# A change to a kernel

A Trainium2 kernel in Tile for eight cores. Each change is traced through the code before it is run; then its result is given, and at the end why.

## The inputs

From the reference program:

~~~python
kernel_name = 'mk_seq_preln_d2_jaxref_r4_888953'
~~~

The reference program's inputs, by name, type and shape, before any split over the cores:

~~~text
L0_attn_x: bfloat16 [8, 512, 256]
L0_attn_wq: bfloat16 [64, 256]
L0_attn_wk: bfloat16 [64, 256]
L0_attn_wv: bfloat16 [64, 256]
L0_attn_wo: bfloat16 [256, 64]
L0_ffn_gate_w: bfloat16 [8, 256]
L0_ffn_wg: bfloat16 [8, 256, 352]
L0_ffn_wu: bfloat16 [8, 256, 352]
L0_ffn_wd: bfloat16 [8, 352, 256]
L0_ffn_swg: bfloat16 [256, 704]
L0_ffn_swu: bfloat16 [256, 704]
L0_ffn_swd: bfloat16 [704, 256]
L1_attn_Wq: bfloat16 [256, 256]
L1_attn_bq: bfloat16 [256]
L1_attn_Wk: bfloat16 [256, 256]
L1_attn_bk: bfloat16 [256]
L1_attn_Wv: bfloat16 [256, 256]
L1_attn_bv: bfloat16 [256]
L1_attn_Wp: bfloat16 [256, 256]
L1_attn_bp: bfloat16 [256]
L1_ffn_W1: bfloat16 [8, 256, 1024]
L1_ffn_W2: bfloat16 [8, 1024, 256]
L1_ffn_Wg: bfloat16 [256, 8]
L1_ffn_bg: bfloat16 [8]
~~~

## The kernel

This version passes the check below. Parts that the changes do not touch are left out, as marked.

~~~python
import math
from contextlib import ExitStack
import concourse.bass as bass
import concourse.tile as tile
from concourse import mybir
BF = mybir.dt.bfloat16
F32 = mybir.dt.float32
I16 = mybir.dt.int16
ACT = mybir.ActivationFunctionType
ALU = mybir.AluOpType
AX = mybir.AxisListType
# ... lines 12 to 17 stand in the diff
def kernel(tc, ins, outs):
    with ExitStack() as stack:
        _body(tc, ins, outs, stack)
def _body(tc, ins, outs, stack):
    nc = tc.nc
    out = outs[0]
    V, S, G, T = nc.vector, nc.scalar, nc.gpsimd, nc.tensor
    H = (0, 1)
    const = stack.enter_context(tc.sbuf_pool(name="const", bufs=1))
    wts = stack.enter_context(tc.sbuf_pool(name="wts", bufs=1))
    work = stack.enter_context(tc.sbuf_pool(name="work", bufs=1))
    ps = stack.enter_context(tc.psum_pool(name="ps", bufs=2))
    psg = stack.enter_context(tc.psum_pool(name="psg", bufs=4))
    psa = stack.enter_context(tc.psum_pool(name="psa", bufs=2))
    stack.enter_context(tc.manual_schedule(engines={mybir.EngineType.PE}))
    def mm(shape, dt=F32, name="mm"):
        return ps.tile(shape, dt, name=name, tag="mm", padded_shape=None)
    def big(shape, dt=F32, name="gu"):
# ... lines 36 to 42 stand in the diff
    onesb = const.tile([P, P], BF, name="onesb")
    ident = const.tile([P, P], BF, name="ident")
    ones256 = const.tile([P, P], BF, name="ones256")
    identf = const.tile([P, P], F32, name="identf")
    warm = const.tile([P, 1], F32, name="warm")
    V.memset(onesb[:], 1.0)
    G.affine_select(out=ident[:], in_=onesb[:], pattern=[[-1, P]], compare_op=ALU.is_equal, fill=0.0, base=0, channel_multiplier=1)
    V.memset(warm[:], 0.0)
    S.activation(out=warm[:], in_=warm[:], func=ACT.Exp)
# ... lines 52 to 54 left out
    onesf = const.tile([P, 1], F32, name="onesf")
# ... lines 56 to 60 left out
    wkv = const.tile([P, 256], BF, name="wkv")
    wqq = const.tile([P, 256], BF, name="wqq")
# ... lines 63 to 66 left out
    wo = const.tile([P, 2, 64], BF, name="wo")
# ... lines 68 to 77 left out
    wg = wts.tile([P, 8, 2, 352], BF, name="wg")
    wu = wts.tile([P, 8, 2, 352], BF, name="wu")
    wd = wts.tile([P, 8, 3, 256], BF, name="wd")
    for e in range(0, 8, 2):
        nc.sync.dma_start(out=wg[:, e:e + 2], in_=ins["L0_ffn_wg"][e:e + 2].rearrange("e (k p) i -> p e k i", p=P))
        nc.sync.dma_start(out=wu[:, e:e + 2], in_=ins["L0_ffn_wu"][e:e + 2].rearrange("e (k p) i -> p e k i", p=P))
        nc.sync.dma_start(out=wd[32:128, e:e + 2, 2], in_=ins["L0_ffn_wd"][e:e + 2, 256:352, :].rearrange("e p d -> p e d"))
# ... lines 85 to 93 stand in the diff
                nc.sync.dma_start(out=b[32 * h:32 * h + 16, :], in_=ins["L1_attn_" + n].rearrange("(g h d) -> h d g", h=4, d=16)[h])
    bvb = const.tile([P, 256], BF, name="bvb")
    bpb = const.tile([P, 256], BF, name="bpb")
    bgb = const.tile([P, 8], BF, name="bgb")
    nc.sync.dma_start(out=bvb[:], in_=ins["L1_attn_bv"][None, :].to_broadcast([P, 256]))
# ... lines 99 to 102 left out
    W1 = wts.tile([P, 8, 2, 1024], BF, name="W1")
# ... lines 104 to 108 left out
    mprev = const.tile([P, P], BF, name="mprev")
    mnext = const.tile([P, P], BF, name="mnext")
    iot = const.tile([P, P], BF, name="iot")
    wqp = const.tile([P, 2, 16, 32], BF, name="wqp")
    wkp = const.tile([P, 2, 16, 32], BF, name="wkp")
# ... lines 114 to 120 stand in the diff
        G.iota(iot[:], pattern=[[1, P]], base=0, channel_multiplier=0, allow_small_or_imprecise_dtypes=True)
        G.memset(swd[0:64, 5, :], 0.0)
        G.memset(wd[0:32, :, 2, :], 0.0)
        G.affine_select(out=mprev[:], in_=onesb[:], pattern=[[1, P]], compare_op=ALU.is_ge, fill=0.0, base=0, channel_multiplier=-1)
        G.affine_select(out=mnext[:], in_=onesb[:], pattern=[[-1, P]], compare_op=ALU.is_ge, fill=0.0, base=0, channel_multiplier=1)
# ... lines 126 to 129 left out
    def rstd_of(var, nm):
        ve = work.tile([P, 2], F32, name="ve" + nm)
        rs = work.tile([P, 2], F32, name="rs" + nm)
        V.tensor_scalar(out=ve[:], in0=var, scalar1=1e-5, scalar2=None, op0=ALU.add)
        G.tensor_tensor(out=rs[:], in0=ve[:], in1=mhalf[:], op=ALU.pow)
        return ve, rs
    def stats(xt, nm):
        st = work.tile([P, 2, 6], F32, name="st" + nm)
        mv = work.tile([P, 2, 2], F32, name="mv" + nm)
        for t in range(2):
            V.bn_stats(out=st[:, t], in_=xt[:, t])
        for t in range(2):
            V.bn_aggr(out=mv[:, t], in_=st[:, t])
        return mv
    x1 = [work.tile([P, 2, 256], F32, name="x1_%d" % h, tag="xa%d" % h) for h in H]
    gTc = const.tile([P, 2, 8], F32, name="gTc")
# ... lines 146 to 157 stand in the diff
            for t in range(2):
                for k in range(2):
# ... lines 160 to 165 stand in the diff
            V.reciprocal(out=r2[:], in_=ve[:])
            V.tensor_scalar(out=nmu[:], in0=mv[:, :, 0], scalar1=-1.0, scalar2=None, op0=ALU.mult)
            r20.append(r2)
            nm0.append(nmu)
            rs0.append(rs)
        psw = big([P, P], F32, "psw")
        for k in range(2):
            T.matmul(psw[:], onesb[:], wT[:, 0, k], start=(k == 0), stop=(k == 1))
        sw = ph0.tile([P, P], F32, name="sw")
# ... lines 175 to 233 stand in the diff
        pg = mm([P, 8], F32, "pgm")
        for k in range(2):
            T.matmul(pg[:], ones256[:], g[:, k], start=(k == 0), stop=(k == 1))
        V.tensor_tensor(out=gc[:], in0=g[:], in1=pg[:, None, :].to_broadcast([P, 2, 8]), op=ALU.subtract)
    gT = const.tile([P, 2, 8], BF, name="gT")
    def gate_weights():
        pgw = mm([P, 2, 8], BF, "pgw")
        for k in range(2):
            T.transpose(pgw[:, k], gw[:, k * P:(k + 1) * P], ident[0:8, 0:8])
        V.tensor_copy(out=gT[:], in_=pgw[:])
# ... lines 244 to 256 stand in the diff
                T.matmul(pl[:, t], xf[:, k, t * P:(t + 1) * P], gc[:, k], start=(k == 0), stop=(k == 1))
        return pl
    def transposed(s, nm, tag, eng):
        pt = mm([P, 2, 256], BF, "pt" + nm)
        sT = work.tile([P, 2, 256], BF, name="sT" + nm, tag=tag)
        for t in range(2):
            for k in range(2):
                T.transpose(pt[:, k, t * P:(t + 1) * P], s[:, t, k * P:(k + 1) * P], ident[:])
        if eng is S:
            S.copy(out=sT[:], in_=pt[:])
# ... lines 267 to 293 stand in the diff
        for t in range(2):
# ... lines 295 to 314 stand in the diff
        exs = work.tile([P, 2, 8], F32, name="exs" + nm)
        zs = work.tile([P, 2], F32, name="zs" + nm)
        s2 = work.tile([P, 2], F32, name="s2" + nm)
        for t in range(2):
            S.activation(out=ex[:, t], in_=lg[:, t], func=ACT.Exp, scale=rs[:, t:t + 1], bias=nb[:, t:t + 1], accum_out=zs[:, t:t + 1])
        for t in range(2):
            V.scalar_tensor_tensor(out=exs[:, t], in0=ex[:, t], scalar=1.0, in1=selb[:, t], op0=ALU.mult, op1=ALU.mult, accum_out=s2[:, t:t + 1])
        V.scalar_tensor_tensor(out=s2[:], in0=zs[:], scalar=1e-20, in1=s2[:], op0=ALU.mult, op1=ALU.add)
        V.reciprocal(out=s2[:], in_=s2[:])
        w20[h] = work.tile([P, 2, 8, 2], BF, name="w2" + nm)
        G.tensor_tensor(out=exs[:], in0=exs[:], in1=s2[:, :, None].to_broadcast([P, 2, 8]), op=ALU.mult)
        G.tensor_copy(out=w20[h][:, :, :, 0], in_=exs[:])
        G.tensor_tensor(out=w20[h][:, :, :, 1], in0=exs[:], in1=w20[h][:, :, :, 0], op=ALU.subtract)
# ... lines 328 to 333 left out
        V.tensor_reduce(out=wsl[h][:], in_=pw[:], axis=AX.X, op=ALU.add)
    def gather_part(xg, g, xh, cap, per, c):
        n = per * cap
        for k in range(2):
            pg = mm([P, n], F32, "pga")
            for t in range(2):
                T.matmul(pg[:], xh[:, t, k * P:(k + 1) * P], g[:, t, c * per:(c + 1) * per, :].rearrange("p a b -> p (a b)"), start=(t == 0), stop=(t == 1))
            if k == 0:
                V.tensor_copy(out=xg[:, k, c * n:(c + 1) * n], in_=pg[:])
            else:
                S.copy(out=xg[:, k, c * n:(c + 1) * n], in_=pg[:])
    def glu(pg, pu, shape, out, nm):
        th = hp.tile([P] + shape, BF, name="th" + nm, tag="th", bufs=3)
        t1 = hp.tile([P] + shape, BF, name="t1" + nm, tag="t1", bufs=3)
        S.activation(out=th[:], in_=pg, func=ACT.Tanh, scale=0.5)
        V.scalar_tensor_tensor(out=t1[:], in0=th[:], scalar=1.0, in1=pg, op0=ALU.add, op1=ALU.mult)
        V.scalar_tensor_tensor(out=out, in0=t1[:], scalar=0.5, in1=pu, op0=ALU.mult, op1=ALU.mult)
    shT = [None, None]
    def shared_up(h, m):
        if m == 0:
            shT[h] = work.tile([P, 6, 256], BF, name="shT%d" % h, tag="shT")
        c0 = min(m * P, 576)
        p = big([P, 2, 256], F32, "sgu")
# ... lines 357 to 363 stand in the diff
            po0[h] = acc([P, 2, 256], F32, "po0")
        for t in range(2):
            T.matmul(po0[h][:, t], shT[h][:, m, t * P:(t + 1) * P], swd[:, m], start=(m == 0 and t == 0), stop=False, skip_group_check=True)
    def l0_gather(h, c):
        if c == 0:
            xg0[h] = work.tile([P, 2, 8 * C0], BF, name="xg0%d" % h, tag="xg%d" % h)
        gather_part(xg0[h], g0[h], xh1[h], C0, 4, c)
    def l0_flip(h, q):
        if q == 0:
            st0[h] = work.tile([C0, 8, 256], BF, name="st0%d" % h, tag="st%d" % h)
        pt = mm([C0, 4, 256], BF, "pst")
        for e in range(4):
            for t in range(2):
                T.transpose(pt[:, e, t * P:(t + 1) * P], g0[h][:, t, 4 * q + e, :], ident[:])
        if q == 0:
            S.copy(out=st0[h][:, 4 * q:4 * q + 4], in_=pt[:])
        else:
            V.tensor_copy(out=st0[h][:, 4 * q:4 * q + 4], in_=pt[:])
    def l0_experts(h, fill):
        hTs, ys = {}, {}
# ... lines 384 to 391 left out
            hTs[e] = hp.tile([P, 3, C0], BF, name="hT", tag="hT", bufs=3)
# ... lines 393 to 411 left out
        V.tensor_tensor(out=x2[h][:], in0=po0[h][:], in1=x1[h][:], op=ALU.add)
    bqf = const.tile([P, 4], F32, name="bqf")
    bkf = const.tile([P, 4], F32, name="bkf")
    def attn_weights(n):
# ... lines 416 to 421 left out
        else:
            S.activation(out=(wqp if n == "Wq" else wkp)[:, :, :, 0:16], in_=pt[:].rearrange("p k (h d) -> p k h d", d=16),
                         func=ACT.Copy, scale=1.0 / 16 if n == "Wq" else 1.0)
            G.tensor_scalar(out=(bqf if n == "Wq" else bkf)[:], in0=(bqs if n == "Wq" else bks)[:], scalar1=1.0 / 16 if n == "Wq" else 1.0, scalar2=None, op0=ALU.mult)
# ... lines 426 to 442 stand in the diff
        V.tensor_scalar(out=qT[h][:, g], in0=p[:, 0], scalar1=bqf[:, g:g + 1], scalar2=None, op0=ALU.add)
        S.activation(out=kT[h][:, g], in_=p[:, 1], func=ACT.Identity, bias=bkf[:, g:g + 1], scale=1.0)
    def vv(h):
        pv = mm([P, 2, 256], F32, "pv")
# ... lines 447 to 451 left out
    pTs = {}
    exps = []
    def scores(i, j, u):
        pS = [big([P, 4, P], F32, "pS%d" % s) for s in range(2)]
        for g in range(4):
            for s in range(2):
# ... lines 458 to 467 stand in the diff
    oo = {}
    def attend_pv(i):
        js = [j for j in (i - 1, i, i + 1) if 0 <= j < 4]
        po = acc([P, 16, 17], F32, "poa")
        first = True
        for j in js:
            for s in range(4):
                for g in range(4):
                    hd = 4 * g + s
                    T.matmul(po[:, hd], pTs[i, j, s][:, g], vaug[j // 2][:, j % 2, hd, :], start=first, stop=(j == js[-1]), skip_group_check=True)
                    first = False
        rsum = hp.tile([P, 16], F32, name="rsum")
        V.tensor_copy(out=sums[:, i], in_=po[:, :, 16])
        V.reciprocal(out=rsum[:], in_=sums[:, i])
        o = hp.tile([P, 16, 16], BF, name="o")
        V.tensor_tensor(out=o[:], in0=po[:, :, 0:16], in1=rsum[:, :, None].to_broadcast([P, 16, 16]), op=ALU.mult)
        oo[i] = o
    def attend_proj(i):
        pt = mm([P, 2, P], BF, "pto")
        for k in range(2):
            T.transpose(pt[:, k], oo[i][:, 8 * k:8 * k + 8, :].rearrange("p a b -> p (a b)"), ident[:])
        oT = hp.tile([P, 2, P], BF, name="oT")
        V.tensor_copy(out=oT[:], in_=pt[:])
        pp = mm([P, 256], F32, "pproj")
# ... lines 492 to 503 stand in the diff
        mx = work.tile([P, 2], F32, name="mx" + nm)
        V.tensor_reduce(out=mx[:], in_=lg[:], axis=AX.X, op=ALU.max)
        selb = work.tile([P, 2, 8], BF, name="selb" + nm)
        V.tensor_tensor(out=selb[:], in0=lg[:], in1=mx[:, :, None].to_broadcast([P, 2, 8]), op=ALU.is_ge)
        sel1[h] = selb
        xh3[h] = work.tile([P, 2, 256], BF, name="xh" + nm, tag="xh%d" % h)
# ... lines 510 to 529 stand in the diff
            for e in (2 * pr, 2 * pr + 1):
# ... lines 531 to 538 stand in the diff
        def down(pr):
            py = mm([P, 256], F32, "py1")
            for m in range(8):
                for i, e in enumerate((2 * pr, 2 * pr + 1)):
                    T.matmul(py[64 * i:64 * i + 64], hTs[e][:, m], W2[:, e, m], start=(m == 0), stop=(m == 7))
            y = hp.tile([P, 256], BF, name="y1%d" % h, tag="y", bufs=3)
            V.tensor_copy(out=y[:], in_=py[:])
            ys[pr] = y
        def scatter(pr):
# ... lines 548 to 554 stand in the diff
        for pr in range(4):
            down(pr)
            if pr + 2 < 4:
# ... lines 558 to 577 stand in the diff
            nc.sync.dma_start(out=x3[h][:], in_=x1d[h][:, :, :])
# ... lines 579 to 585 stand in the diff
            zs = work.tile([P, 2, 3], F32, name="zs" + nm)
            V.tensor_copy(out=lg[:], in_=pl[:])
            for t in range(2):
                V.max(out=m8[:, t], in_=lg[:, t])
            V.scalar_tensor_tensor(out=zs[:, :, 2], in0=m8[:, :, 0], scalar=-1.0, in1=rs[:], op0=ALU.mult, op1=ALU.mult)
            for t in range(2):
                S.activation(out=ex[:, t], in_=lg[:, t], func=ACT.Exp, scale=rs[:, t:t + 1], bias=zs[:, t, 2:3], accum_out=zs[:, t, 0:1])
            for t in range(2):
                V.scalar_tensor_tensor(out=ex[:, t], in0=lg[:, t], scalar=m8[:, t, 1:2], in1=ex[:, t], op0=ALU.is_ge, op1=ALU.mult, accum_out=zs[:, t, 1:2])
# ... lines 595 to 601 stand in the diff
            for m in range(6):
                shared_up(h, m)
            for m in range(6):
                shared_down(h, m)
            V.tensor_tensor(out=x2[h][:], in0=po0[h][:], in1=xt[:], op=ALU.add)
            for e in range(8):
                for m in range(3):
# ... lines 609 to 613 left out
                    glu(p[:, 0], p[:, 1], [256], shT[h][:, m], "s")
                for t in range(2):
                    py = mm([P, 256], F32, "py")
                    for m in range(3):
# ... lines 618 to 624 stand in the diff
        for i in range(4):
            js = [j for j in (i - 1, i, i + 1) if 0 <= j < 4]
            n = len(js) * P
# ... lines 628 to 638 stand in the diff
                    for a, j in enumerate(js):
                        c = slice(a * P, (a + 1) * P)
                        if j == i:
                            V.tensor_copy(out=sc[:, c], in_=pS[:, c])
# ... lines 643 to 651 left out
                    for a, j in enumerate(js):
                        V.tensor_copy(out=pTs[i, j, s][:, g], in_=pt[:, a])
            attend_pv(i)
            attend_proj(i)
        for h in H:
# ... lines 657 to 670 stand in the diff
            hT = work.tile([P, 8, 256], BF, name="hT" + nm, tag="st0")
            for e in range(8):
                for m in range(8):
                    ph = big([P, 256], F32, "phf")
                    for k in range(2):
                        T.matmul(ph[:], W1[:, e, k, m * P:(m + 1) * P], xT[:, k], start=(k == 0), stop=(k == 1))
                    S.activation(out=hT[:, m], in_=ph[:], func=ACT.Gelu_apprx_tanh)
                for t in range(2):
                    py = mm([P, 256], F32, "pyf")
# ... lines 680 to 687 stand in the diff
                f[0](*f[1:])
        return run
    x1d = [nc.dram_tensor("x1d%d" % h, [P, 2, 256], F32) for h in H]
# ... lines 691 to 714 stand in the diff
    fa[1].append((l0_gather, 1, 0))
    fa[2].append((l0_gather, 1, 1))
    fa[3].append((l0_flip, 1, 0))
    fa[4].append((l0_flip, 1, 1))
# ... lines 719 to 724 stand in the diff
    fb = {0: [(norm2, 0)],
          1: [(qk, 0, 0), (qk, 0, 1)],
          2: [(qk, 0, 2), (qk, 0, 3)],
          3: [(vv, 0), (scores, 0, 0, 0)],
# ... lines 729 to 733 left out
    norm2(1)
    for g in range(4):
        qk(1, g)
    vv(1)
# ... lines 738 to 767 stand in the diff
            cc.remote_dma_broadcast_einops(every[h], mine[h][:], remote_sem=recv, repeat="R p f -> S p R f")
            cc.wait_inc(recv, 16, acquire=[every[h]])
        for r in range(8):
            nc.sync.dma_start(out=out[r, 256 * h:256 * h + 256].rearrange("(t p) e -> p t e", p=P), in_=every[h][:, r].rearrange("p (t e) -> p t e", t=2))
~~~

## The check

Each version is built for the chip and then run in the instruction-level simulator with its race detector on. The run must end, and the outputs must be finite and agree with the reference within bounds. A version can fail by a data race, a semaphore race, a deadlock, NaN or inf, wrong values, a read of memory that it has not written, or a refusal by the build. The simulator fills memory that was never written with NaN and refuses most reads of bytes that still belong to an earlier tile. Tile gives a tile its slot at its first write; tiles of one tag take their slots in the order in which the code first writes them, while other ready work may be reordered; a deadlock over slots is found when the kernel is built.

## Change 1, to the kernel above

~~~diff
--- before.py
+++ after.py
@@ -12,6 +12,7 @@
 ALL = ("core_a", "core_b", "hbm")
 P = 128
 C0 = 112
+HARD = 4096.0
 C1 = 64
 def input_shard_spec():
     return {"L0_attn_x": (ALL, None, None)}
@@ -36,7 +37,7 @@
         return psg.tile(shape, dt, name=name, tag="gu")
     def acc(shape, dt=F32, name="acc"):
         return psa.tile(shape, dt, name=name, tag="acc")
-    x = [work.tile([P, 2, 256], BF, name="x%d" % h) for h in H]
+    x = [work.tile([P, 2, 256], BF, name="x%d" % h, tag="x%d" % h) for h in H]
     xr = ins["L0_attn_x"][0].rearrange("(t p) e -> p t e", p=P)
     for h in H:
         nc.sync.dma_start(out=x[h][:], in_=xr[:, 2 * h:2 * h + 2])
@@ -85,9 +86,10 @@
         for e1 in (e, e + 1):
             nc.sync.dma_start(out=wd[:, e1, 0:2], in_=ins["L0_ffn_wd"][e1, 0:256, :].rearrange("(k p) d -> p k d", p=P))
     wa = {}
-    for n in ("Wq", "Wk", "Wv", "Wp"):
-        wa[n] = const.tile([P, 2, 256], BF, name="a_" + n)
-        nc.sync.dma_start(out=wa[n][:], in_=ins["L1_attn_" + n].rearrange("(k p) e -> p k e", p=P))
+    every0 = const.tile([P, 8, 512], BF, name="every0")
+    for i, n in enumerate(("Wq", "Wk", "Wv", "Wp")):
+        wa[n] = every0[:, i, :].rearrange("p (k e) -> p k e", k=2)
+        nc.sync.dma_start(out=wa[n], in_=ins["L1_attn_" + n].rearrange("(k p) e -> p k e", p=P))
     with nc.allow_non_contiguous_dma(reason="256 bias values into strips"):
         for h in range(4):
             for b, n in ((bqs, "bq"), (bks, "bk")):
@@ -114,7 +116,7 @@
     wvT = const.tile([P, 2, 256], BF, name="wvT")
     wpT = const.tile([P, 2, 256], BF, name="wpT")
     vaug = [work.tile([P, 2, 16, 17], BF, name="vaug%d" % h) for h in H]
-    vio = const.tile([P, 4, 2, 8], F32, name="vio")
+    vio = const.tile([P, 6, 2, 8], F32, name="vio")
     def late_constants():
         V.tensor_copy(out=identf[:], in_=ident[:])
         G.affine_select(out=ltri[:], in_=onesb[:], pattern=[[1, P]], compare_op=ALU.is_gt, fill=0.0, base=0, channel_multiplier=-1)
@@ -146,12 +148,12 @@
     Wgc = const.tile([P, 2, 8], F32, name="Wgc")
     with tc.sbuf_pool(name="ph0", bufs=1, reuse_waits="tile") as ph0:
         wT = ph0.tile([P, 2, 2, P], BF, name="wT")
+        xT = [ph0.tile([P, 2, 256], BF, name="xT%d" % h) for h in H]
         ptr = [mm([P, 2, P], BF, "ptr") for _ in range(2)]
-        for i, w in enumerate((wkv, wqq)):
+        def flip_w(i, w):
             for k in range(2):
                 T.transpose(ptr[i][:, k], w[:, k * P:(k + 1) * P], ident[:])
             S.copy(out=wT[:, i], in_=ptr[i][:])
-        xT = [ph0.tile([P, 2, 256], BF, name="xT%d" % h) for h in H]
         nm0, r20, rs0 = [], [], []
         for h in H:
             pxT = big([P, 2, 256], BF, "pxT")
@@ -160,6 +162,8 @@
                     T.transpose(pxT[:, k, t * P:(t + 1) * P], x[h][:, t, k * P:(k + 1) * P], ident[:])
             mv = stats(x[h], "0%d" % h)
             S.copy(out=xT[h][:], in_=pxT[:])
+            if h == 0:
+                flip_w(0, wkv)
             ve, rs = rstd_of(mv[:, :, 1], "0%d" % h)
             r2 = work.tile([P, 2], F32, name="r2%d" % h)
             nmu = work.tile([P, 2], F32, name="nmu%d" % h)
@@ -175,59 +179,61 @@
         S.copy(out=sw[:], in_=psw[:])
         kvf = ph0.tile([P, 4, P], F32, name="kvf")
         vf = ph0.tile([P, 4, 64], F32, name="vf")
-        for h in H:
-            for t in range(2):
-                pkv = mm([P, P], F32, "pkv")
-                for k in range(2):
-                    T.matmul(pkv[:], xT[h][:, k, t * P:(t + 1) * P], wT[:, 0, k], start=(k == 0), stop=(k == 1))
-                i = 2 * h + t
-                V.scalar_tensor_tensor(out=kvf[:, i], in0=sw[:], scalar=nm0[h][:, t:t + 1], in1=pkv[:], op0=ALU.mult, op1=ALU.add)
-                S.activation(out=vf[:, i], in_=kvf[:, i, 64:128], func=ACT.Copy, scale=r20[h][:, t:t + 1])
-        pwo = big([64, 2, P], BF, "pwo")
-        for k in range(2):
-            T.transpose(pwo[:, k], wo[:, k], ident[:])
-        woT = ph0.tile([64, 256], F32, name="woT")
-        S.copy(out=woT[:], in_=pwo[:].rearrange("p a b -> p (a b)"))
-        pe = acc([64, 64], F32, "pe")
-        for i in range(4):
-            T.matmul(pe[:], vf[:, i], kvf[:, i, 0:64], start=(i == 0), stop=(i == 3))
-        mb = big([P, P], F32, "mb")
-        for k in range(2):
-            T.matmul(mb[:], ones256[:], wT[:, 1, k], start=(k == 0), stop=(k == 1))
-        eT = ph0.tile([64, 2, 64], F32, name="eT")
-        V.tensor_scalar(out=eT[:], in0=pe[:, None, :].to_broadcast([64, 2, 64]), scalar1=math.sqrt(3.0 / 64), scalar2=None, op0=ALU.mult)
         wc = ph0.tile([P, 2, P], F32, name="wc")
         wch = ph0.tile([P, 2, P], BF, name="wch")
         wcl = ph0.tile([P, 2, P], BF, name="wcl")
-        V.tensor_tensor(out=wc[:], in0=wT[:, 1], in1=mb[:, None, :].to_broadcast([P, 2, P]), op=ALU.subtract)
-        S.copy(out=wch[:], in_=wc[:])
-        G.tensor_tensor(out=wcl[:], in0=wc[:], in1=wch[:], op=ALU.subtract)
-        pm = acc([P, 256], F32, "pm")
-        T.matmul(pm[:], eT[:].rearrange("p a b -> p (a b)"), woT[:], start=True, stop=True)
-        qc = ph0.tile([P, 512], BF, name="qc")
-        qt = ph0.tile([P, 512], BF, name="qt")
-        pq = big([P, 512], F32, "pq")
-        n = 0
-        for w in (wch, wcl):
-            for k in range(2):
-                for h in H:
-                    T.matmul(pq[:, 256 * h:256 * h + 256], w[:, k], xT[h][:, k], start=(n == 0), stop=(n >= 6), skip_group_check=True)
+        pwo = big([64, 2, P], BF, "pwo")
+        woT = ph0.tile([64, 256], F32, name="woT")
+        for h in H:
+            pkv = acc([P, 2, P], F32, "pkv")
+            for t in range(2):
+                for k in range(2):
+                    T.matmul(pkv[:, t], xT[h][:, k, t * P:(t + 1) * P], wT[:, 0, k], start=(k == 0), stop=(k == 1))
+            for t in range(2):
+                i = 2 * h + t
+                V.scalar_tensor_tensor(out=kvf[:, i], in0=sw[:], scalar=nm0[h][:, t:t + 1], in1=pkv[:, t], op0=ALU.mult, op1=ALU.add)
+                S.activation(out=vf[:, i], in_=kvf[:, i, 64:128], func=ACT.Copy, scale=r20[h][:, t:t + 1])
+            if h == 0:
+                flip_w(1, wqq)
+                mb = mm([P, P], F32, "mb")
+                for k in range(2):
+                    T.matmul(mb[:], ones256[:], wT[:, 1, k], start=(k == 0), stop=(k == 1))
+                V.tensor_tensor(out=wc[:], in0=wT[:, 1], in1=mb[:, None, :].to_broadcast([P, 2, P]), op=ALU.subtract)
+                V.tensor_copy(out=wch[:], in_=wc[:])
+                G.tensor_tensor(out=wcl[:], in0=wc[:], in1=wch[:], op=ALU.subtract)
+        for k in range(2):
+            T.transpose(pwo[:, k], wo[:, k], ident[:])
+        S.copy(out=woT[:], in_=pwo[:].rearrange("p a b -> p (a b)"))
+        pe = mm([64, 64], F32, "pe")
+        for i in range(4):
+            T.matmul(pe[:], vf[:, i], kvf[:, i, 0:64], start=(i == 0), stop=(i == 3))
+        eT = ph0.tile([64, 2, 64], F32, name="eT")
+        V.tensor_scalar(out=eT[:], in0=pe[:, None, :].to_broadcast([64, 2, 64]), scalar1=math.sqrt(3.0 / 64), scalar2=None, op0=ALU.mult)
+        qc = [ph0.tile([P, 256], BF, name="qc%d" % h) for h in H]
+        qt = [ph0.tile([P, 256], BF, name="qt%d" % h) for h in H]
+        pq = [big([P, 256], F32, "pq") for h in H]
+        for h in H:
+            n = 0
+            for w in (wch, wcl):
+                for k in range(2):
+                    T.matmul(pq[h][:], w[:, k], xT[h][:, k], start=(n == 0), stop=(n == 3))
                     n += 1
-        S.copy(out=qt[64:128, :], in_=pq[64:128, :])
-        S.copy(out=qc[0:64, :], in_=pq[0:64, :])
+            S.copy(out=qt[h][64:128, :], in_=pq[h][64:128, :])
+            S.copy(out=qc[h][0:64, :], in_=pq[h][0:64, :])
+            V.tensor_tensor(out=qc[h][64:128, :], in0=pq[h][64:128, :], in1=qt[h][64:128, :], op=ALU.subtract)
         mh = ph0.tile([P, 256], BF, name="mh")
         ml = ph0.tile([P, 256], BF, name="ml")
         G.memset(ml[64:128, :], 0.0)
+        pm = mm([P, 256], F32, "pm")
+        T.matmul(pm[:], eT[:].rearrange("p a b -> p (a b)"), woT[:], start=True, stop=True)
         V.tensor_copy(out=mh[:], in_=pm[:])
         V.tensor_tensor(out=ml[0:64, :], in0=pm[0:64, :], in1=mh[0:64, :], op=ALU.subtract)
-        V.tensor_tensor(out=qc[64:128, :], in0=pq[64:128, :], in1=qt[64:128, :], op=ALU.subtract)
         late_constants()
         for h in H:
             for t in range(2):
-                po = mm([P, 256], F32, "po")
-                c = (2 * h + t) * P
-                T.matmul(po[:], qc[:, c:c + P], mh[:], start=True, stop=False)
-                T.matmul(po[:], qc[:, c:c + P], ml[:], start=False, stop=True)
+                po = big([P, 256], F32, "po")
+                T.matmul(po[:], qc[h][:, t * P:(t + 1) * P], mh[:], start=True, stop=False)
+                T.matmul(po[:], qc[h][:, t * P:(t + 1) * P], ml[:], start=False, stop=True)
                 V.scalar_tensor_tensor(out=x1[h][:, t], in0=po[:], scalar=rs0[h][:, t:t + 1], in1=x[h][:, t], op0=ALU.mult, op1=ALU.add)
     hp = stack.enter_context(tc.sbuf_pool(name="hp", bufs=2, reuse_waits="tile"))
     def centred(g, gc):
@@ -244,13 +250,17 @@
         centred(gT, gTc)
     def normed(xt, mv, rs, nm, tag, t):
         V.tensor_scalar(out=nm[:, t], in0=xt[:, t], scalar1=mv[:, t, 0:1], scalar2=rs[:, t:t + 1], op0=ALU.subtract, op1=ALU.mult)
-    def raw_logits(xt, gc, nm):
+    xfs = {}
+    def flipped(xt, nm):
         pt = big([P, 2, 256], F32, "pt" + nm)
         for t in range(2):
             for k in range(2):
                 T.transpose(pt[:, k, t * P:(t + 1) * P], xt[:, t, k * P:(k + 1) * P], identf[:])
         xf = hp.tile([P, 2, 256], F32, name="xf" + nm, tag="xf", bufs=1)
         S.copy(out=xf[:], in_=pt[:])
+        xfs[nm] = xf
+    def raw_logits(gc, nm):
+        xf = xfs[nm]
         pl = mm([P, 2, 8], F32, "pl" + nm)
         for t in range(2):
             for k in range(2):
@@ -267,27 +277,30 @@
         else:
             V.tensor_copy(out=sT[:], in_=pt[:])
         return sT
-    def places(selb, cap, nm, vcol):
+    def places(selb, cap, nm, checks):
         pp = mm([P, 2, 8], F32, "pp" + nm)
         T.matmul(pp[:], ltri[:], selb[:], start=True, stop=False, skip_group_check=True)
         T.matmul(pp[:, 1], onesb[:], selb[:, 0], start=False, stop=True, skip_group_check=True)
         posm = work.tile([P, 2, 8], F32, name="posm" + nm)
+        pos = work.tile([P, 2, 8], BF, name="pos" + nm)
         V.scalar_tensor_tensor(out=posm[:], in0=selb[:], scalar=-1000.0, in1=pp[:], op0=ALU.mult, op1=ALU.add)
-        ov = work.tile([P, 2, 8], F32, name="ov" + nm)
-        G.tensor_scalar(out=ov[:], in0=posm[:], scalar1=float(cap - 1000), scalar2=None, op0=ALU.is_ge)
-        G.tensor_tensor(out=vio[:, vcol], in0=ov[:], in1=selb[:], op=ALU.mult)
-        return posm
-    def one_hot(posm, cap, nm, tag):
-        g = work.tile([P, 2, 8, cap], BF, name="g" + nm, tag=tag)
-        for t in range(2):
-            for e in range(8):
-                V.tensor_scalar(out=g[:, t, e, :], in0=iot[:, 0:cap], scalar1=posm[:, t, e:e + 1], scalar2=1000.0, op0=ALU.subtract, op1=ALU.is_equal)
+        V.tensor_scalar(out=pos[:], in0=posm[:], scalar1=1000.0, scalar2=None, op0=ALU.add)
+        for col, c in checks:
+            ov = work.tile([P, 2, 8], F32, name="ov%s%d" % (nm, col))
+            G.tensor_scalar(out=ov[:], in0=posm[:], scalar1=float(c - 1000), scalar2=1.0 if c == C1 else HARD, op0=ALU.is_ge, op1=ALU.mult)
+            G.tensor_tensor(out=vio[:, col], in0=ov[:], in1=selb[:], op=ALU.mult)
+        return pos
+    def one_hot(pos, cap, nm, tag, g=None):
+        if g is None:
+            g = work.tile([P, 2, 8, cap], BF, name="g" + nm, tag=tag)
+        for t in range(2):
+            V.tensor_tensor(out=g[:, t], in0=iot[:, None, 0:cap].to_broadcast([P, 8, cap]), in1=pos[:, t, :, None].to_broadcast([P, 8, cap]), op=ALU.is_equal)
         return g
     x2 = [work.tile([P, 2, 256], F32, name="x2_%d" % h) for h in H]
     xh1, xT1, wsl, g0, st0, xg0, w20, sel0 = ([None, None] for _ in range(8))
     def l0_logits(h):
         nm = "1%d" % h
-        pl = raw_logits(x1[h], gTc, nm)
+        pl = raw_logits(gTc, nm)
         lg = work.tile([P, 2, 8], F32, name="lg" + nm)
         V.tensor_copy(out=lg[:], in_=pl[:])
         m8 = work.tile([P, 2, 8], F32, name="m8" + nm)
@@ -295,20 +308,29 @@
             V.max(out=m8[:, t], in_=lg[:, t])
         selb = work.tile([P, 2, 8], BF, name="selb" + nm)
         V.tensor_tensor(out=selb[:], in0=lg[:], in1=m8[:, :, 1:2].to_broadcast([P, 2, 8]), op=ALU.is_ge)
+        sel0[h] = (lg, m8, selb)
+    mr0 = [None, None]
+    def l0_stats(h):
+        nm = "1%d" % h
+        flipped(x1[h], nm)
         mv = stats(x1[h], nm)
         _, rs = rstd_of(mv[:, :, 1], nm)
+        mr0[h] = mv, rs
         xh1[h] = work.tile([P, 2, 256], BF, name="xh" + nm, tag="xh%d" % h)
-        sel0[h] = (lg, m8, selb, mv, rs)
     def l0_norm(h):
-        lg, m8, selb, mv, rs = sel0[h]
+        mv, rs = mr0[h]
         for t in range(2):
             normed(x1[h], mv, rs, xh1[h], None, t)
         xT1[h] = transposed(xh1[h], "h1%d" % h, "xT%d" % h, S)
     def l0_places(h):
         nm = "1%d" % h
-        lg, m8, selb, mv, rs = sel0[h]
-        posm = places(selb, C0, nm, h)
-        g0[h] = one_hot(posm, C0, nm, "g%d" % h)
+        lg, m8, selb = sel0[h]
+        pos = places(selb, C0, nm, [(h, C0)])
+        g0[h] = one_hot(pos, C0, nm, "g%d" % h)
+    def l0_weights(h):
+        nm = "1%d" % h
+        lg, m8, selb = sel0[h]
+        rs = mr0[h][1]
         nb = work.tile([P, 2], F32, name="nb" + nm)
         V.scalar_tensor_tensor(out=nb[:], in0=m8[:, :, 0], scalar=-1.0, in1=rs[:], op0=ALU.mult, op1=ALU.mult)
         ex = work.tile([P, 2, 8], F32, name="ex" + nm)
@@ -357,7 +379,13 @@
         for i, w in enumerate((swg, swu)):
             for k in range(2):
                 T.matmul(p[:, i], w[:, k, c0:c0 + P], xT1[h][:, k], start=(k == 0), stop=(k == 1))
-        glu(p[:, 0], p[:, 1], [256], shT[h][:, m], "s")
+        th = hp.tile([P, 256], BF, name="ths", tag="th", bufs=3)
+        t1 = hp.tile([P, 256], BF, name="t1s", tag="t1", bufs=3)
+        u = hp.tile([P, 256], BF, name="us", tag="oT")
+        S.activation(out=th[:], in_=p[:, 0], func=ACT.Tanh, scale=0.5)
+        S.activation(out=u[:], in_=p[:, 1], func=ACT.Copy, scale=0.5)
+        V.scalar_tensor_tensor(out=t1[:], in0=th[:], scalar=1.0, in1=p[:, 0], op0=ALU.add, op1=ALU.mult)
+        G.tensor_tensor(out=shT[h][:, m], in0=t1[:], in1=u[:], op=ALU.mult)
     po0 = [None, None]
     def shared_down(h, m):
         if m == 0:
@@ -426,17 +454,18 @@
     qT = [work.tile([P, 4, 256], BF, name="qT%d" % h) for h in H]
     kT = [work.tile([P, 4, 256], BF, name="kT%d" % h) for h in H]
     xT2 = [None, None]
-    def norm2(h):
+    def norm2(h, xh=None):
         mv = stats(x2[h], "2%d" % h)
         _, rs = rstd_of(mv[:, :, 1], "2%d" % h)
-        xh = work.tile([P, 2, 256], BF, name="xh2%d" % h, tag="xh%d" % h)
+        if xh is None:
+            xh = work.tile([P, 2, 256], BF, name="xh2%d" % h, tag="xh%d" % h)
         for t in range(2):
             normed(x2[h], mv, rs, xh, None, t)
         xT2[h] = transposed(xh, "2%d" % h, "xT%d" % h, S)
         for t in range(2):
             G.tensor_tensor(out=x2[h][:, t], in0=x2[h][:, t], in1=bpb[:], op=ALU.add)
     def qk(h, g):
-        p = mm([P, 2, 256], F32, "pqk")
+        p = (mm if h == 0 else big)([P, 2, 256], F32, "pqk")
         for i, w in enumerate((wqp, wkp)):
             for k in range(2):
                 T.matmul(p[:, i], w[:, k, 4 * g:4 * g + 4, :].rearrange("p a b -> p (a b)"), xT2[h][:, k], start=(k == 0), stop=(k == 1))
@@ -458,10 +487,10 @@
                 r = slice(32 * (2 * u + s), 32 * (2 * u + s) + 32)
                 T.matmul(pS[s][:, g], kT[j // 2][r, g, (j % 2) * P:(j % 2 + 1) * P], qT[i // 2][r, g, (i % 2) * P:(i % 2 + 1) * P], start=True, stop=True)
         for s in range(2):
-            pT = hp.tile([P, 4, P], BF, name="pT", tag="pT", bufs=16)
+            pT = hp.tile([P, 4, P], BF, name="pT", tag="pT", bufs=15)
             exps.append(S.activation(out=pT[:], in_=pS[s][:], func=ACT.Exp))
             if i != j:
-                V.tensor_tensor(out=pT[:], in0=pT[:], in1=(mprev if j == i + 1 else mnext)[:, None, :].to_broadcast([P, 4, P]), op=ALU.mult)
+                (G if (i, j) in ((1, 0), (2, 1)) else V).tensor_tensor(out=pT[:], in0=pT[:], in1=(mprev if j == i + 1 else mnext)[:, None, :].to_broadcast([P, 4, P]), op=ALU.mult)
             pTs[i, j, 2 * u + s] = pT
     sums = work.tile([P, 4, 16], F32, name="sums")
     x3 = [work.tile([P, 2, 256], F32, name="x3_%d" % h, tag="xa%d" % h) for h in H]
@@ -492,12 +521,18 @@
         for k in range(2):
             T.matmul(pp[:], oT[:, k], wpT[:, k], start=(k == 0), stop=(k == 1))
         V.tensor_tensor(out=x3[i // 2][:, i % 2], in0=pp[:], in1=x2[i // 2][:, i % 2], op=ALU.add)
-    xh3, g1, xg1, st1, sel1 = ([None, None] for _ in range(5))
+    xh3, g1, xg1, st1, sel1, pos1 = ([None, None] for _ in range(6))
+    mr1 = [None, None]
+    def l1_stats(h):
+        nm = "3%d" % h
+        flipped(x3[h], nm)
+        mv = stats(x3[h], nm)
+        _, rs = rstd_of(mv[:, :, 1], nm)
+        mr1[h] = mv, rs
     def l1_logits(h):
         nm = "3%d" % h
-        mv = stats(x3[h], nm)
-        _, rs = rstd_of(mv[:, :, 1], nm)
-        pl = raw_logits(x3[h], Wgc, nm)
+        mv, rs = mr1[h]
+        pl = raw_logits(Wgc, nm)
         lg = work.tile([P, 2, 8], F32, name="lg" + nm)
         for t in range(2):
             V.scalar_tensor_tensor(out=lg[:, t], in0=pl[:, t], scalar=rs[:, t:t + 1], in1=bgb[:], op0=ALU.mult, op1=ALU.add)
@@ -510,20 +545,20 @@
         for t in range(2):
             normed(x3[h], mv, rs, xh3[h], None, t)
     def l1_places(h):
-        posm = places(sel1[h], C1, "3%d" % h, 2 + h)
-        g1[h] = one_hot(posm, C1, "3%d" % h, "g%d" % h)
+        pos1[h] = places(sel1[h], C1, "3%d" % h, [(2 + h, C1), (4 + h, 2 * C1)])
+        g1[h] = one_hot(pos1[h], C1, "3%d" % h, "g%d" % h)
     def l1_gather(h):
         xg1[h] = work.tile([P, 2, 8 * C1], BF, name="xg1%d" % h, tag="xg%d" % h)
         gather_part(xg1[h], g1[h], xh3[h], C1, 8, 0)
-    def l1_flip(h):
-        st1[h] = work.tile([P, 4, 256], BF, name="st1%d" % h, tag="st%d" % h)
+    def l1_flip(h, tag=None):
+        st1[h] = work.tile([P, 4, 256], BF, name="st1%d" % h, tag=tag or "st%d" % h)
         pt = mm([P, 4, 256], BF, "pst1")
         for pr in range(4):
             for t in range(2):
                 T.transpose(pt[:, pr, t * P:(t + 1) * P], g1[h][:, t, 2 * pr:2 * pr + 2, :].rearrange("p a b -> p (a b)"), ident[:])
         V.tensor_copy(out=st1[h][:], in_=pt[:])
-    mine = [work.tile([P, 512], BF, name="mine%d" % h) for h in H]
-    def l1_experts(h, fill):
+    mine = [work.tile([P, 512], BF, name="mine%d" % h, tag="x%d" % h) for h in H]
+    def l1_experts(h, fill, xg, st, finish):
         hTs, ys = {}, {}
         po = []
         def up(pr):
@@ -531,8 +566,8 @@
                 ph = big([P, 8, C1], F32, "ph1")
                 for m in range(8):
                     for k in range(2):
-                        T.matmul(ph[:, m], W1[:, e, k, m * P:(m + 1) * P], xg1[h][:, k, e * C1:(e + 1) * C1], start=(k == 0), stop=(k == 1))
-                hT = hp.tile([P, 8, C1], BF, name="hT1", tag="pT", bufs=16)
+                        T.matmul(ph[:, m], W1[:, e, k, m * P:(m + 1) * P], xg[:, k, e * C1:(e + 1) * C1], start=(k == 0), stop=(k == 1))
+                hT = hp.tile([P, 8, C1], BF, name="hT1", tag="pT", bufs=15)
                 gl = S.activation(out=hT[:], in_=ph[:], func=ACT.Gelu_apprx_tanh)
                 tc.add_manual_dep(gl.ins, exps[-1].ins.name, mybir.DependencyInfo(mybir.DependencyClass.NoSync, mybir.DependencyReason.DATA), reason="table order")
                 hTs[e] = hT
@@ -548,7 +583,7 @@
             if pr == 0:
                 po.append(acc([P, 2, 256], F32, "po1"))
             for t in range(2):
-                T.matmul(po[0][:, t], st1[h][:, pr, t * P:(t + 1) * P], ys[pr][:], start=(pr == 0 and t == 0), stop=(pr == 3), skip_group_check=True)
+                T.matmul(po[0][:, t], st[:, pr, t * P:(t + 1) * P], ys[pr][:], start=(pr == 0 and t == 0), stop=(pr == 3), skip_group_check=True)
         up(0)
         fill(0)
         up(1)
@@ -558,20 +593,21 @@
                 up(pr + 2)
             fill(pr + 1)
             scatter(pr)
-        V.tensor_tensor(out=mine[h][:].rearrange("p (t e) -> p t e", t=2), in0=po[0][:], in1=x3[h][:], op=ALU.add)
+        finish(po[0])
     def flag():
         ok = work.tile([P, 64], F32, name="ok")
         good = work.tile([P, 2], F32, name="good")
         sm = sums[:].rearrange("p a b -> p (a b)")
         V.tensor_scalar(out=ok[:], in0=sm, scalar1=1e-30, scalar2=None, op0=ALU.is_ge)
         V.scalar_tensor_tensor(out=ok[:], in0=sm, scalar=1e30, in1=ok[:], op0=ALU.is_le, op1=ALU.mult, accum_out=good[:, 0:1])
+        V.tensor_scalar(out=good[:, 0:1], in0=good[:, 0:1], scalar1=-HARD, scalar2=64 * HARD, op0=ALU.mult, op1=ALU.add)
         V.tensor_reduce(out=good[:, 1:2], in_=vio[:].rearrange("p a b c -> p (a b c)"), axis=AX.X, op=ALU.add)
-        V.scalar_tensor_tensor(out=good[:, 0:1], in0=good[:, 0:1], scalar=-1.0, in1=good[:, 1:2], op0=ALU.mult, op1=ALU.add)
         pf = mm([1, 1], F32, "pf")
-        T.matmul(pf[:], good[:, 0:1], onesf[:], start=True, stop=True)
+        for k in range(2):
+            T.matmul(pf[:], good[:, k:k + 1], onesf[:], start=(k == 0), stop=(k == 1))
         fl = work.tile([1, 1], mybir.dt.int32, name="fl")
-        V.tensor_scalar(out=fl[:], in0=pf[:], scalar1=float(64 * P), scalar2=None, op0=ALU.add)
-        return nc.values_load(fl[0:1, 0:1], min_val=0, max_val=1 << 20)
+        V.tensor_copy(out=fl[:], in_=pf[:])
+        return nc.values_load(fl[0:1, 0:1], min_val=0, max_val=1 << 28)
     def slow_path():
         for h in H:
             nm = "f%d" % h
@@ -579,7 +615,8 @@
             xt = x3[h]
             mv = stats(xt, nm)
             _, rs = rstd_of(mv[:, :, 1], nm)
-            pl = raw_logits(xt, gTc, nm)
+            flipped(xt, nm)
+            pl = raw_logits(gTc, nm)
             lg = work.tile([P, 2, 8], F32, name="lg" + nm)
             m8 = work.tile([P, 2, 8], F32, name="m8" + nm)
             ex = work.tile([P, 2, 8], F32, name="ex" + nm)
@@ -595,7 +632,7 @@
                 V.scalar_tensor_tensor(out=zs[:, t, 0:1], in0=zs[:, t, 0:1], scalar=1e-20, in1=zs[:, t, 1:2], op0=ALU.mult, op1=ALU.add)
                 V.reciprocal(out=zs[:, t, 0:1], in_=zs[:, t, 0:1])
                 V.tensor_scalar(out=ex[:, t], in0=ex[:, t], scalar1=zs[:, t, 0:1], scalar2=None, op0=ALU.mult)
-            xh = work.tile([P, 2, 256], BF, name="xh" + nm, tag="xh%d" % h)
+            xh = xh3[h]
             for t in range(2):
                 normed(xt, mv, rs, xh, None, t)
             xT1[h] = transposed(xh, nm, "xT%d" % h, S)
@@ -618,7 +655,7 @@
                         T.matmul(py[:], shT[h][:, m, t * P:(t + 1) * P], wd[:, e, m], start=(m == 0), stop=(m == 2))
                     V.scalar_tensor_tensor(out=x2[h][:, t], in0=py[:], scalar=ex[:, t, e:e + 1], in1=x2[h][:, t], op0=ALU.mult, op1=ALU.add)
         for h in H:
-            norm2(h)
+            norm2(h, xh3[h])
             for g in range(4):
                 qk(h, g)
             vv(h)
@@ -628,11 +665,11 @@
             for s in range(4):
                 r = slice(32 * s, 32 * s + 32)
                 for j in js:
-                    pTs[i, j, s] = hp.tile([P, 4, P], BF, name="pT", tag="pT", bufs=16)
+                    pTs[i, j, s] = hp.tile([P, 4, P], BF, name="pT", tag="pT", bufs=15)
                 for g in range(4):
                     pS = big([P, n], F32, "pSf")
                     sc = hp.tile([P, 512], F32, name="sc", tag="xf", bufs=1)
-                    pb = hp.tile([P, 512], BF, name="pb", tag="o")
+                    pb = hp.tile([P, 512], BF, name="pb", tag="pT", bufs=15)
                     mx = hp.tile([P, 2], F32, name="mxf", tag="rsum")
                     for a, j in enumerate(js):
                         T.matmul(pS[:, a * P:(a + 1) * P], qT[i // 2][r, g, (i % 2) * P:(i % 2 + 1) * P], kT[j // 2][r, g, (j % 2) * P:(j % 2 + 1) * P], start=True, stop=True)
@@ -657,14 +694,15 @@
             nm = "g%d" % h
             mv = stats(x3[h], nm)
             _, rs = rstd_of(mv[:, :, 1], nm)
-            pl = raw_logits(x3[h], Wgc, nm)
+            flipped(x3[h], nm)
+            pl = raw_logits(Wgc, nm)
             lg = work.tile([P, 2, 8], F32, name="lg" + nm)
             mx = work.tile([P, 2], F32, name="mx" + nm)
             for t in range(2):
                 V.scalar_tensor_tensor(out=lg[:, t], in0=pl[:, t], scalar=rs[:, t:t + 1], in1=bgb[:], op0=ALU.mult, op1=ALU.add)
             V.tensor_reduce(out=mx[:], in_=lg[:], axis=AX.X, op=ALU.max)
             V.tensor_tensor(out=lg[:], in0=lg[:], in1=mx[:, :, None].to_broadcast([P, 2, 8]), op=ALU.is_ge)
-            xh = work.tile([P, 2, 256], BF, name="xh" + nm, tag="xh%d" % h)
+            xh = xh3[h]
             for t in range(2):
                 normed(x3[h], mv, rs, xh, None, t)
             xT = transposed(xh, nm, "xT%d" % h, S)
@@ -680,8 +718,33 @@
                     for m in range(8):
                         T.matmul(py[:], hT[:, m, t * P:(t + 1) * P], W2[:, e, m], start=(m == 0), stop=(m == 7))
                     V.scalar_tensor_tensor(out=x3[h][:, t], in0=py[:], scalar=lg[:, t, e:e + 1], in1=x3[h][:, t], op0=ALU.mult, op1=ALU.add)
-        V.tensor_copy(out=mine[0][:].rearrange("p (t e) -> p t e", t=2), in_=x3[0][:])
-        G.memset(xg1[1][:], 0.0)
+        V.tensor_copy(out=halves(1), in_=x3[1][:])
+    def halves(h):
+        return mine[h][:].rearrange("p (t e) -> p t e", t=2)
+    def to_mine(h):
+        return lambda po: V.tensor_tensor(out=halves(h), in0=po[:], in1=x3[h][:], op=ALU.add)
+    def second_round():
+        for h in H:
+            nm = "r%d" % h
+            pos = work.tile([P, 2, 8], BF, name="pos" + nm)
+            V.tensor_scalar(out=pos[:], in0=pos1[h][:], scalar1=-float(C1), scalar2=None, op0=ALU.add)
+            one_hot(pos, C1, nm, None, g1[h])
+            xg = work.tile([P, 2, 8 * C1], BF, name="xg" + nm, tag="xg0")
+            gather_part(xg, g1[h], xh3[h], C1, 8, 0)
+            l1_flip(h, "st0")
+            def add(po, h=h):
+                if h == 0:
+                    V.tensor_tensor(out=x3[0][:], in0=po[:], in1=halves(0), op=ALU.add)
+                else:
+                    V.tensor_tensor(out=halves(1), in0=po[:], in1=halves(1), op=ALU.add)
+            l1_experts(h, filler({}), xg, st1[h], add)
+    def rare(bad):
+        l1_experts(1, filler({}), xg1[1], st1[1], to_mine(1))
+        with tc.If(bad >= int(HARD)) as much:
+            slow_path()
+        with much.Else():
+            second_round()
+        G.tensor_copy(out=halves(0), in_=x3[0][:])
     def filler(lists):
         def run(i):
             for f in lists.get(i, ()):
@@ -691,24 +754,28 @@
     for h in H:
         nc.sync.dma_start(out=x1d[h][:, :, :], in_=x1[h][:])
     gate_weights()
+    l0_stats(0)
+    l0_stats(1)
     l0_logits(0)
     l0_logits(1)
     l0_norm(0)
     l0_places(0)
     shared_up(0, 0)
     shared_up(0, 1)
+    l0_places(1)
+    l0_norm(1)
     l0_gather(0, 0)
     shared_up(0, 2)
+    l0_gather(0, 1)
     shared_up(0, 3)
-    l0_norm(1)
-    l0_gather(0, 1)
+    l0_weights(0)
     l0_flip(0, 0)
     shared_up(0, 4)
+    l0_weights(1)
     l0_slot_weights(0)
+    l0_flip(0, 1)
     shared_up(0, 5)
-    l0_places(1)
-    l0_flip(0, 1)
-    for m in range(6):
+    for m in range(4):
         shared_down(0, m)
     fa = {e: [(shared_up, 1, e)] for e in range(6)}
     fa[0].append((l0_slot_weights, 1))
@@ -719,6 +786,7 @@
     fa[5] += [(attn_weights, "Wq"), (attn_weights, "Wk")]
     fa[6] = [(attn_weights, "Wv"), (attn_weights, "Wp"), (centred, Wg, Wgc)]
     fa[7] = [(shared_down, 1, m) for m in range(3)]
+    fa[0] = [(shared_down, 0, 4), (shared_down, 0, 5)] + fa[0]
     l0_experts(0, filler(fa))
     for m in range(3, 6):
         shared_down(1, m)
@@ -738,30 +806,36 @@
     scores(1, 2, 0)
     scores(1, 2, 1)
     scores(2, 1, 0)
+    scores(2, 1, 1)
     attend_pv(1)
-    scores(2, 1, 1)
-    attend_proj(1)
     scores(2, 2, 0)
     scores(2, 2, 1)
+    attend_proj(1)
+    scores(2, 3, 0)
+    l1_stats(0)
+    scores(2, 3, 1)
     l1_logits(0)
-    scores(2, 3, 0)
-    scores(2, 3, 1)
+    scores(3, 3, 0)
+    attend_pv(2)
+    scores(3, 3, 1)
     l1_places(0)
-    attend_pv(2)
     scores(3, 2, 0)
     attend_proj(2)
     scores(3, 2, 1)
     l1_gather(0)
-    scores(3, 3, 0)
-    scores(3, 3, 1)
     l1_flip(0)
     attend_pv(3)
-    l1_experts(0, filler({0: [(attend_proj, 3)], 1: [(l1_logits, 1)], 2: [(l1_places, 1)], 3: [(l1_gather, 1)], 4: [(l1_flip, 1)]}))
-    bad = flag()
-    with tc.If(bad > 0):
-        slow_path()
-    l1_experts(1, filler({}))
-    every = [w[:].rearrange("p a b c -> p (a b c)")[:, 0:4096].rearrange("p (r f) -> p r f", r=8) for w in (wg, wu)]
+    state = {}
+    def early_flag():
+        state["bad"] = flag()
+    l1_experts(0, filler({0: [(attend_proj, 3)], 1: [(l1_stats, 1)], 2: [(l1_logits, 1)], 3: [(l1_places, 1)], 4: [(l1_gather, 1), (l1_flip, 1), (early_flag,)]}),
+               xg1[0], st1[0], to_mine(0))
+    st_second = st1[1]
+    with tc.If(state["bad"] > 0, preferred_fallthrough_block=False) as unusual:
+        rare(state["bad"])
+    with unusual.Else():
+        l1_experts(1, filler({}), xg1[1], st_second, to_mine(1))
+    every = [every0[:], wg[:].rearrange("p a b c -> p (a b c)")[:, 0:4096].rearrange("p (r f) -> p r f", r=8)]
     for h in H:
         with tc.collective(replica_groups=[list(range(8))], shared_outs=[every[h]], sems=1) as cc:
             (recv,) = cc.sems
~~~

### Trace

1. Hunks in order.
 - `HARD`; `x` gets tags `x0`/`x1`, later shared by `mine`.
 - `wa` becomes views of rows 0..3 of a new `every0` [P,8,512].
 - `vio` grows to 6 columns.
 - ph0: `flip_w` is split, `pkv` moves to `acc`, `pe`/`pm`/`mb` to `mm`, `po` to `big`; `qc`/`qt`/`pq` are per half.
 - `flipped` is split from `raw_logits` (tag `xf`, bufs=1).
 - `places` returns bf16 `pos`; `one_hot` becomes a broadcast compare.
 - The l0/l1 stages are split, and `shared_up` gets tile `u` (tag `oT`) and a G multiply.
 - `qk(1)` uses `big`; `pT` goes from 16 to 15 bufs; G does two masks.
 - `l1_experts` takes `xg`, `st`, `finish`; the flag is weighted; `second_round` and `rare` are added.
 - The order of the main sequence and the final If/Else change.

2. PSUM in ph0. The `big` tag is written in the order pxT0, pxT1, psw, pwo, pq0, pq1, po×4, over four slots. The po tiles follow the copies that read psw, pwo, pq0 and pq1, and none of those copies depends on a po. The `mm` order is ptr0, ptr1, mb, pe, pm: two slots, each reader a plain V or S op whose inputs precede it on PE. `ptr[1]` is requested early but written only in `flip_w(1, wqq)`, which is where it takes its slot. No cycle.

3. Does `start=(k == 0)` for `pkv[:, 1]` damage `pkv[:, 0]` in the same bank? The t=0 group has both its k terms before t=1 starts. The Trainium skill's PSUM page says `first_mm` clears bits, not data, so t=0 keeps its sum. For `pq[h]`, n runs 0..3 in a tile per half, with stop at 3.

4. Operands in ph0. `qc[h][64:128]` takes PSUM and SBUF inputs, both at partition 64, so not two PSUM inputs. `wcl` on G reads only SBUF. `wT[:, 0]` is written at h=0, before `psw` and `pkv`; `wT[:, 1]` is written before `mb` and `pq`. Each name has a writer.

5. `xf` has one buffer, yet `l0_stats(0); l0_stats(1)` precede `l0_logits(0)`. Is that a slot deadlock? PE does transposes 0, then transposes 1 into a second `big` tile, then logits 0. Only `S.copy(out=xf[:]...)` of half 1 waits for the first xf. Logits 0 releases xf, the copy runs, and logits 1 follows. S is outside the manual schedule, so other S work can be placed ahead. The wait resolves.

6. bf16 `pos`. For a selected token, pp-1000+1000 = pp, at most 255, exact in bf16. An unselected one is about 1000 or more and cannot match `iot` 0..111. In the second round, pos-64 sends the first 64 negative and the unselected to about 936 and above. In `one_hot`, in0 broadcasts to [P,8,112] and in1 to the same shape, matching `g[:, t]`. Values hold.

7. `shared_up`: `u` is S's copy of p[:,1] scaled by 0.5, `t1` is V's, and G multiplies two SBUF tiles. `shT` has one slot for both halves. `shT[1]` is first written in `shared_up(1, 0)`, and `shared_down(0,4)` and `(0,5)` are prepended to `fa[0]`, ahead of it on PE. The release of `shT[0]` is thus reachable. Each half keeps its own `po0`, and its start at m=0 still comes before the experts. The body of `l0_experts` is partly left out, but the x2 addition is its last line.

8. `pT` with 15 slots. The fb lines holding the first scores and presumably `attend_pv(0)` are not printed. Taking i=0 released, i=1 holds 12; `scores(2,1,0)` gives 14 and `scores(2,1,1)` wants 16 before `attend_pv(1)`. Only the 16th Exp waits. The PE matmuls write pS in `big`, and the following `attend_pv(1)` needs just the i=1 tiles, so 12 slots return. Later, i=2 has 12, `scores(3,3,0)` makes 14, then `attend_pv(2)` frees. In the slow path one i holds 12 plus `pb`, of the same 1024 bytes; slots come from a free pool, so that fits.

9. Flag. The columns are (0,1), (2,4), (3,5): all six are written before `early_flag` in fill 4, which follows `l1_places(1)` in fill 3. `sums` is complete after `attend_pv(3)`. With no trouble, 64·(-4096)+64·4096 = 0 and vio sums to 0, so fl = 0. The maximum is near 2^26, under 2^28.

10. Branch state. `rare` reads `xg1[1]` and `st1[1]`; the outer Else reads `xg1[1]` and `st_second`. Does the If side steal those slots in trace order? `second_round` uses tags `xg0` and `st0`, and the slow path's hT uses `st0`. The slow path now reuses `xh3[h]` instead of a new `xh` tile, so `second_round` still finds it. No tile needed in an Else is displaced.

11. Second round values. `x3[0]` = po + mine0, then G copies it to mine0; half 1 adds into mine1 in place. The slow path puts x3[1] into mine1 and x3[0] into mine0. Every route fills both.

12. `mine` on tags x0/x1: `x` is last read in the x1 addition, long before. `mine[1]` is first written inside a branch and again in the Else; both writes are V's, and tag `x1` has its slot free only after all accessors of `x[1]`.

13. `every0`: rows 4..7 are unwritten and unread until the collective, and `wa` is last used by `attn_weights`. The slow path does not call that, so arrivals meet no later reader. The readiness handshake belongs to `tc.collective`, as `shared_outs` names the buffer. The lines in `attn_weights` that index `wa[n]` are not printed.

14. Space: every0 +8192, wa −4096, mine −2048, one pT −1024, pb out of `o` −1024: about zero, plus a few hundred bytes of small tiles. The total cannot be formed.

15. Weighing. No printed line gives a failure. Remaining doubt sits in the small space growth and the nested branches. The riskiest new access is xf of half 1 written before half 0's logits; it is closed by PE reaching `l0_logits(0)` without needing that copy. A pass is expected.

Verdict before the run: it passes the check (chance of passing: 77 in 100).

### Result

The version passed the check.

## Why change 1 passed

A near version deadlocked:

~~~text
concourse.bass_interp.DeadlockException: Deadlock detected!
Tile xhf0_2632 (needed by I-2633, InstTensorScalarPtr from kernel.py::252) is waiting for a slot of tag 'xh0' of pool 'work' (bufs=1); all of that tag's slots are held by xh30_1811.
Tile xhf1_3090 (needed by I-3091, InstTensorScalarPtr from kernel.py::252) is waiting for a slot of tag 'xh1' of pool 'work' (bufs=1); all of that tag's slots are held by xh31_2242.
If the tiles on a line above must be live at the same time, raise bufs= for their tag or give some of them another tag.
[cut]
~~~

From that version to this one:

~~~diff
--- before.py
+++ after.py
@@ -455,8 +455,9 @@
     kT = [work.tile([P, 4, 256], BF, name="kT%d" % h) for h in H]
     xT2 = [None, None]
-    def norm2(h):
+    def norm2(h, xh=None):
         mv = stats(x2[h], "2%d" % h)
         _, rs = rstd_of(mv[:, :, 1], "2%d" % h)
-        xh = work.tile([P, 2, 256], BF, name="xh2%d" % h, tag="xh%d" % h)
+        if xh is None:
+            xh = work.tile([P, 2, 256], BF, name="xh2%d" % h, tag="xh%d" % h)
         for t in range(2):
             normed(x2[h], mv, rs, xh, None, t)
@@ -632,5 +633,5 @@
                 V.reciprocal(out=zs[:, t, 0:1], in_=zs[:, t, 0:1])
                 V.tensor_scalar(out=ex[:, t], in0=ex[:, t], scalar1=zs[:, t, 0:1], scalar2=None, op0=ALU.mult)
-            xh = work.tile([P, 2, 256], BF, name="xh" + nm, tag="xh%d" % h)
+            xh = xh3[h]
             for t in range(2):
                 normed(xt, mv, rs, xh, None, t)
@@ -655,5 +656,5 @@
                     V.scalar_tensor_tensor(out=x2[h][:, t], in0=py[:], scalar=ex[:, t, e:e + 1], in1=x2[h][:, t], op0=ALU.mult, op1=ALU.add)
         for h in H:
-            norm2(h)
+            norm2(h, xh3[h])
             for g in range(4):
                 qk(h, g)
@@ -702,5 +703,5 @@
             V.tensor_reduce(out=mx[:], in_=lg[:], axis=AX.X, op=ALU.max)
             V.tensor_tensor(out=lg[:], in0=lg[:], in1=mx[:, :, None].to_broadcast([P, 2, 8]), op=ALU.is_ge)
-            xh = work.tile([P, 2, 256], BF, name="xh" + nm, tag="xh%d" % h)
+            xh = xh3[h]
             for t in range(2):
                 normed(x3[h], mv, rs, xh, None, t)
@@ -830,8 +831,9 @@
     l1_experts(0, filler({0: [(attend_proj, 3)], 1: [(l1_stats, 1)], 2: [(l1_logits, 1)], 3: [(l1_places, 1)], 4: [(l1_gather, 1), (l1_flip, 1), (early_flag,)]}),
                xg1[0], st1[0], to_mine(0))
+    st_second = st1[1]
     with tc.If(state["bad"] > 0, preferred_fallthrough_block=False) as unusual:
         rare(state["bad"])
     with unusual.Else():
-        l1_experts(1, filler({}), xg1[1], st1[1], to_mine(1))
+        l1_experts(1, filler({}), xg1[1], st_second, to_mine(1))
     every = [every0[:], wg[:].rearrange("p a b c -> p (a b c)")[:, 0:4096].rearrange("p (r f) -> p r f", r=8)]
     for h in H:
~~~

The easiest place to break is the life of `xh3[h]` across the branches. `second_round` reads it late, in `gather_part(xg, g1[h], xh3[h], C1, 8, 0)`, and it stands in the Else arm that the code writes after `slow_path`. Tag `xh%d` lives in `work` with `bufs=1`.

In the near version `slow_path` began a new tile with `name="xh" + nm, tag="xh%d" % h`, where `nm` is `f0` or `f1`. The message shows exactly that: `xhf0_2632` waits for tag `xh0`, held by `xh30_1811`, and `xhf1_3090` for `xh1`, held by `xh31_2242`. The holder has an accessor still to come, so its release cannot precede the waiter.

This version writes `xh = xh3[h]` in both norms of `slow_path` and passes `norm2(h, xh3[h])`, so no second tile of the tag is asked for. The overwrite harms nothing, since the two arms exclude each other. The rule, that a tile is released only after all its accessors, comes from Tile's behaviour; the message agrees with it, though it names only the holder and not the later reader in `second_round`.

`st_second = st1[1]` keeps a second point right: `l1_flip(h, "st0")` rebinds `st1[1]` while the If arm is built, so the outer Else would otherwise name that tile. That fault alone was not run.

On a chip. No chip run of this version is shown, and a pass in the simulator leaves that open.

The trace in hindsight. The forecast was right. Step 10 decided it: "so `second_round` still finds it" names the reuse of `xh3[h]`, but not the slot cycle a new tile would make, nor the rebinding of `st1[1]`.

Step 12 miscounts in "both writes are V's": four printed V writes target half 1, namely `to_mine(1)` in `rare` and in the outer Else, the `add` of `second_round`, and the copy in `slow_path`. All are V's, but its conclusion stands because `x[1]` is released only after all its accessors.

Step 8 is wrong that the first scores are not printed, since `fb[3]` shows `(scores, 0, 0, 0)`; it also guessed at the unprinted `attend_pv(0)`; steps 7 and 13 leaned on left-out lines. Step 14 could not total the space. The pass settles the doubts over space and over slots in the nested branches; which arm the run took is not printed, so it does not show that the values of every arm are right.

To carry over. When an arm of a branch allocates a tile of a `bufs=1` tag, check whether an arm written later still reads the tag's present holder. Check too whether building one arm rebinds a Python name that a later arm uses.
